# A change to a kernel

A Trainium2 kernel in raw Bass. Each change is traced through the code before it is run; then its result is given, and at the end why.

## The inputs

From the reference program:

~~~python
kernel_name = 'mk_seq_preln_d1_jaxref_r8_18ed53'
~~~

The reference program's inputs, by name, type and shape:

~~~text
L0_attn_x: float32 [4, 512, 128]
L0_attn_W_kqv: float32 [128, 384]
L0_attn_m: float32 [16, 1, 1]
L0_ffn_Wqkv: float32 [6, 128, 3072]
L0_ffn_q_scale: float32 [6, 64]
L0_ffn_k_scale: float32 [6, 64]
L0_ffn_Wo: float32 [6, 1024, 128]
L0_ffn_ln_g: float32 [6, 128]
L0_ffn_ln_b: float32 [6, 128]
L0_ffn_W1: float32 [6, 128, 682]
L0_ffn_b1: float32 [6, 682]
L0_ffn_W2: float32 [6, 341, 128]
L0_ffn_b2: float32 [6, 128]
~~~

## The kernel

This version passes the check below. Parts that the changes do not touch are left out, as marked.

~~~python
from contextlib import ExitStack
import numpy as np
import concourse.bass as bass
from concourse import mybir
F32 = mybir.dt.float32
F32R = mybir.dt.float32r
BF16 = mybir.dt.bfloat16
ALU = mybir.AluOpType
ACT = mybir.ActivationFunctionType
AX_X = mybir.AxisListType.X
P = 128
SEQS, TOK, D = 4, 512, 128
CHUNKS = TOK // P
HEADS = 16
GLOBAL_DIM = D // HEADS
GROUP = 4
SLOT = P // GROUP
MAX_ROW = 3 * GLOBAL_DIM + 4
GROUPS = SEQS * GROUP
# ... lines 20 to 22 left out
DEPTH = 6
DIM_HEAD = 64
INNER = HEADS * DIM_HEAD
PAIRS = INNER // P
WINDOW = 32
BLOCKS = TOK // WINDOW
QK_SCALE = 8.0
FFN = int(D * 4 * 2 / 3)
FFN_TILES = [(j * P, min(P, FFN - j * P)) for j in range(-(-FFN // P))]
NF = len(FFN_TILES)
BODIES = DEPTH * SEQS
HALVES = 2 * BODIES
LN_EPS = 1e-5
MASKED = -1e30
NORM_SHIFT = 20
# ... lines 38 to 43 stand in the diff
    t = np.arange(TOK, dtype=np.float32)
    freqs = t[:, None] * inv_freq[None, :]
    freqs = np.concatenate([freqs, freqs], -1)
    base = ((half + np.float32(0.4 * DIM_HEAD)) / np.float32(1.4 * DIM_HEAD)).astype(np.float32)
    power = ((t - TOK // 2) / np.float32(WINDOW // 2)).astype(np.float32)
    scale = base[None, :] ** power[:, None]
    scale = np.concatenate([scale, scale], -1).astype(np.float32)
    sign = np.where(np.arange(DIM_HEAD) < DIM_HEAD // 2, -1.0, 1.0).astype(np.float32)
# ... lines 52 to 58 stand in the diff
def shape_constants():
    i = np.arange(P)[:, None]
    causal = np.where(np.arange(P)[None, :] <= i, 0.0, MASKED)
    part = np.arange(P)
# ... lines 63 to 85 left out
    mean = np.full((P, P), 1.0 / D, np.float32)
# ... lines 87 to 89 left out
    squares = np.concatenate([eye, mean, in_head, in_pair], 1)
# ... lines 91 to 101 left out
    cols = np.stack([to_q * low_q, low_k, to_q * (real - 2 * low_q), real - 2 * low_k, q_m_hi, q_m_lo,
                     -1.0 * k_m_hi, -1.0 * k_m_lo,
                     np.full(P, LN_EPS), np.full(P, 2.0 ** -64), np.full(P, 0.5 * NORM_SHIFT * np.log(2.0)),
                     np.zeros(P)], 1).astype(np.float32)
# ... lines 106 to 108 left out
def build_program(nc, x, w_kqv, m, w_qkv, q_scale, k_scale, w_o, ln_g, ln_b, w_1, b_1, w_2, b_2,
                  rotary, masks, blocks, wide, out):
    with ExitStack() as ctx:
        def sb(name, shape, dt=F32):
            return ctx.enter_context(nc.sbuf_tensor(name, shape, dt))
        def sem(name):
            return ctx.enter_context(nc.semaphore(name))
        ring = [ctx.enter_context(nc.psum_tensor(f"ring{i}", [P, 2, 512], F32)) for i in range(3)]
# ... lines 117 to 128 left out
        in_head, in_pair = (wide_sb[:, 2 * P + i * SLOT:2 * P + (i + 1) * SLOT] for i in range(2))
        q_pos = wide_sb[:, SQUARES:SQUARES + TOK]
        k_pos = wide_sb[:, SQUARES + TOK:SQUARES + 2 * TOK]
        def const(i, rows=P):
# ... lines 133 to 139 stand in the diff
        x_tok = sb("x_tok", [P, SEQS * CHUNKS, D])
        state = sb("state", [P, SEQS * TOK])
        w_hi = sb("w_hi", [P, 2, PAIRS, P], F32R)
# ... lines 143 to 148 left out
        w2_sb = sb("w2_sb", [P, NF, D])
        xs_parts = sb("xs_parts", [P, 4, TOK], F32R)
        x_flat = x_tok[:].rearrange("p c d -> p (c d)")
# ... lines 152 to 172 stand in the diff
        sq_f = y_f = gates[:, 1, :]
# ... lines 174 to 184 stand in the diff
        m_lo = sq_flat[:, 0:GROUP]
        m_cols = sq_flat[:, 16:16 + 4 * GROUP]
# ... lines 187 to 200 stand in the diff
            "p (i r q) -> p i r q", i=3, r=GROUP)
        ka = [w1_hi[:, 0:TOK], w1_lo[:, 0:TOK], y_hi, y_lo]
        x_rows = nc.dram_tensor("x_rows", (P, SEQS * TOK), F32, kind="Internal").ap()
        r_rows = nc.dram_tensor("r_rows", (2, 8, TOK), F32, kind="Internal").ap()
# ... lines 205 to 211 left out
        s_par = sem("params_loaded")
# ... lines 213 to 215 left out
        s_w = sem("qk_split")
        s_wv = sem("v_weights_loaded")
        s_xst = sem("x_stored")
# ... lines 219 to 221 left out
        v0 = sem("dve_setup")
        s_wo = sem("wo_loaded")
        s_w1 = sem("w1_loaded")
        s_w1s = sem("w1_split")
        s_w2 = sem("w2_loaded")
        s_traw = sem("tables_loaded")
        s_tab = sem("tables_scaled")
# ... lines 229 to 251 left out
        a_inv = sem("g_sums_inverted")
        a_oe = sem("g_heads_normed")
        a_x1 = sem("g_x_residual")
        a_yt = sem("g_y_turned")
        a_state = sem("g_state_ready")
        s_xr = sem("x_shift_loaded")
        s_xc = sem("x_shift_high")
# ... lines 259 to 267 stand in the diff
        s_r = sem("rnorm")
        s_rd = sem("rnorm_stored")
        s_rb = sem("rnorm_spread")
        s_fin = sem("qk_final")
        s_v = sem("v_projected")
        s_ve = sem("v_out")
        s_cp = sem("qk_out")
        s_s = sem("rounded_scores")
        s_mx = sem("max_ready")
        s_tm = sem("max_turned")
        s_nm = sem("max_rows_ready")
        s_st = sem("turned_scores")
# ... lines 280 to 286 left out
        s_oe = sem("attended_out")
        s_nrm = sem("o_feat_ready")
        f_wo = sem("f_wo")
# ... lines 290 to 303 left out
        f_w2 = sem("f_w2")
# ... lines 305 to 318 left out
        PLACE = {step: at for at, step in enumerate(RING)}
# ... lines 320 to 331 left out
        TURNS = turn_order()
# ... lines 333 to 336 left out
        HALF = D // 2
        def some(value):
            return not (isinstance(value, int) and value <= 0)
# ... lines 340 to 343 left out
        def _(sp):
# ... lines 345 to 354 left out
            def load_pair(l, pair):
                sp.dma_start(w_raw[:, pair % 2, :, :],
                             w_qkv[l, :, :].rearrange("d (t n) -> d t n", t=3)[:, 0:2, pair * P:(pair + 1) * P]
                             ).then_inc(s_raw[pair % 2], 16)
            def load_values(l, a):
                at = 2 * INNER + a * INNER // 2
                sp.dma_start(wv_sb[:, 4 * a:4 * a + 4, :],
                             w_qkv[l, :, at:at + INNER // 2].rearrange("d (p n) -> d p n", p=4)).then_inc(s_wv, 16)
            def load_tables(l, par):
                sp.dma_start(tab_sb[:, par * 4 * TOK:(par + 1) * 4 * TOK], rotary.rearrange("p i t -> p (i t)")
                             ).then_inc(s_traw, 16)
            def load_wo(l):
                sp.dma_start(wo_sb[:], w_o[l, :, :].rearrange("(a p) n -> p a n", p=P)).then_inc(s_wo, 16)
            def load_w1(l, par):
                sp.dma_start(tab_sb[:, par * 4 * TOK:par * 4 * TOK + 2 * FFN], w_1[l, :, :]).then_inc(s_w1, 16)
            def load_w2(l):
                sp.dma_start(w2_sb[:, 0:NF - 1, :], w_2[l, 0:(NF - 1) * P, :].rearrange("(a p) n -> p a n", p=P)
                             ).then_inc(s_w2, 16)
                sp.dma_start(w2_sb[0:FFN_TILES[-1][1], NF - 1, :], w_2[l, (NF - 1) * P:FFN, :]).then_inc(s_w2, 16)
            def shifted_input(g, s):
                if some(g - 1):
                    sp.wait_ge(s_v, PAIRS * (g - 1))
                    sp.wait_ge(s_xs, g - 1)
                sp.wait_ge(f_x, 1 if g < SEQS else g - 2)
# ... lines 379 to 401 stand in the diff
                if some(n - 1):
                    sp.wait_ge(s_ib, 32 * (n - 1))
                sp.dma_start(inv_rows[a, :, :], inv_sums[0:P:8, :]).then_inc(s_id, 16)
            def spread_inverses(n, a):
                if some(n):
                    sp.wait_ge(s_nrm, 2 * n)
                sp.wait_ge(s_id, 16 * (n + 1))
                for h in range(2):
                    sp.dma_start(inv_all[DIM_HEAD * h:DIM_HEAD * (h + 1), :, :, :].rearrange("p a b t -> p (a b) t"),
                                 inv_rows[a, 8 * h:8 * h + 8, :].partition_broadcast(DIM_HEAD)).then_inc(s_ib, 16)
            def body(l, s, par, first, last):
                g = SEQS * l + s
                l_next = l + 1 if s == SEQS - 1 and not last else None
# ... lines 415 to 453 stand in the diff
            load_tables(0, 0)
            load_values(0, 0)
            load_values(0, 1)
            for pair in range(PAIRS):
                if pair >= 2:
                    sp.wait_ge(s_w, pair - 1)
                load_pair(0, pair)
            with nc.allow_non_contiguous_dma("per-feature parameters, once"):
                for i, src in enumerate((q_scale, k_scale)):
                    cols = src.rearrange("l d -> d l")
# ... lines 464 to 471 stand in the diff
                    for j, (at, n) in enumerate(FFN_TILES):
                        sp.dma_start(b1_sb[0:n, k * NF + j, :], b_1[:, off + at:off + at + n].rearrange("l d -> d l")
                                     ).then_inc(s_par, 16)
            load_wo(0)
            load_w2(0)
            load_w1(0, 1)
# ... lines 478 to 496 stand in the diff
                for c in range(CHUNKS):
                    i = s * CHUNKS + c
# ... lines 499 to 505 stand in the diff
            pool.memset(m_col[:], 0.0).then_inc(s_zero, 1)
            def split_pair(l, pair):
                pool.wait_ge(s_raw[pair % 2], 16 * (PAIRS // 2 * l + pair // 2 + 1))
                hi, lo = w_hi[:, :, pair, :], w_lo[:, :, pair, :]
                raw = w_raw[:, pair % 2, :, :].rearrange("p t (h a j) -> p t h a j", h=2, a=2)
                hi, lo = (part.rearrange("p t (h j a) -> p t h a j", h=2, a=2) for part in (hi, lo))
                for a in range(2):
                    one = pool.tensor_tensor(hi[:, :, :, a, :], raw[:, :, :, a, :],
                                             zero.unsqueeze(2).unsqueeze(3).to_broadcast([P, 2, 2, DIM_HEAD // 2]), ALU.add)
                one.then_inc(p_hi, 1)
                pool.wait_ge(p_hi, PAIRS * l + pair + 1)
                for a in range(2):
                    one = pool.tensor_tensor(lo[:, :, :, a, :], raw[:, :, :, a, :], hi[:, :, :, a, :].bitcast(F32),
# ... lines 519 to 528 stand in the diff
                for u in range(2):
                    dst = o_feat[:, 4 * a + 2 * u:4 * a + 2 * u + 2, :].rearrange("p g (q t) -> p g q t", q=2)
                    pool.tensor_tensor(dst, dst, inv_all[:, :, 2 * u:2 * u + 2, :].rearrange("p q g t -> p g q t"),
                                       ALU.mult).then_inc(s_nrm, 1)
            def shifted_parts(g, s):
                raw, hi, lo = x_shift[:, s % 2, :], xs_parts[:, 2 * (s % 2), :], xs_parts[:, 2 * (s % 2) + 1, :]
                pool.wait_ge(s_xr, 32 * (g + 1))
                if some(g - 1):
                    pool.wait_ge(s_p, PAIRS * (g - 1))
                pool.tensor_tensor(hi, raw, zero.to_broadcast([P, TOK]), ALU.add).then_inc(s_xc, 1)
                pool.wait_ge(s_xc, g + 1)
                pool.tensor_tensor(lo, raw, hi.bitcast(F32), ALU.subtract).then_inc(s_xs, 1)
            def split_w1(l, par):
                pool.wait_ge(s_w1, 16 * (l + 1))
                if some(l):
                    pool.wait_ge(f_h, 2 * NF * SEQS * l)
                raw = tab_sb[:, par * 4 * TOK:par * 4 * TOK + 2 * FFN]
                pool.tensor_tensor(w1_hi[:], raw, zero.to_broadcast([P, 2 * FFN]), ALU.add).then_inc(p_w1, 1)
                pool.wait_ge(p_w1, l + 1)
                pool.tensor_tensor(w1_lo[:], raw, w1_hi[:].bitcast(F32), ALU.subtract).then_inc(s_w1s, 1)
# ... lines 549 to 574 stand in the diff
                            scale_tables(l + 1, 1 - par)
            pool.wait_ge(s_const, 16 * CONST_LOADS)
            def split_group(g, k):
                j = 2 * g + k
                pool.wait_ge(a_hi, j + 1)
                pool.tensor_tensor(part_hi[:], part_hi[:], (add_q, add_k)[k][:, g % GROUP, :], ALU.add).then_inc(a_mix, 1)
# ... lines 581 to 585 left out
            pool.wait_ge(s_par, 16 * PARAM_LOADS)
# ... lines 587 to 603 left out
        def _(pe):
# ... lines 605 to 753 left out
            def project(g, a, par, i):
                m = 8 * g + 4 * a + i
                pair = 4 * a + i
                pe.wait_ge(s_w, PAIRS * (g // SEQS) + pair + 1)
                if pair == 0:
# ... lines 759 to 774 stand in the diff
                mm.then_inc(s_n2, 1)
            def value_tile(g, a, par, t):
                n = 2 * g + a
                if t == 0:
                    pe.wait_ge(s_wv, 16 * (2 * (g // SEQS) + a + 1))
                    if isinstance(n, int) and n == 1:
                        pe.wait_ge(s_ln, 2)
                    elif some(n - 1):
                        pe.wait_ge(s_lns, n - 1)
# ... lines 784 to 795 stand in the diff
                        mm = pe.matmul(N_BANK[SLOT * pair:SLOT * (pair + 1), j * P:(j + 1) * P],
                                       x_shift[:, par, at:at + WINDOW], wv_sb[:, 4 * a + pair, :], start=True, stop=True)
                mm.then_inc(s_v, 1)
            def max_scores(n, a, u):
                if u == 0:
                    pe.wait_ge(s_fin, 2 * n + 2)
                if some(n):
                    pe.wait_ge(s_oe, 2 * n - 1 + u)
                dst = ring[1 + u]
# ... lines 805 to 807 left out
                for pair in range(2):
                    for i in range(CHUNKS):
                        for c in range(4):
                            for h in range(2):
# ... lines 812 to 814 left out
                                at = pair * 2 * P + i * 2 * WINDOW
                                q0, k0 = 2 * WINDOW * w + 1, 2 * WINDOW * (w - 1) + 1 + 2 * skip
                                mm = pe.matmul(dst[SLOT * c:SLOT * (c + 1), h, at + skip:at + 2 * WINDOW],
                                               rot16[rows, a, 2 * u + pair, 0, q0:q0 + 2 * WINDOW - 1:2],
                                               rot16[rows, a, 2 * u + pair, 1, k0:k0 + 2 * (2 * WINDOW - skip) - 1:2],
                                               start=False, stop=(pair == 1 and i == CHUNKS - 1), skip_group_check=True)
                mm.then_inc(s_s, 1)
# ... lines 822 to 828 stand in the diff
                    mm = pe.matmul(N_BANK[MAX_ROWS:MAX_ROWS + 8, i * P:(i + 1) * P],
                                   neg_max[:, i:i + 29:CHUNKS], eye16, start=True, stop=True)
                mm.then_inc(s_tm, 1)
            def turned_scores(n, a, e):
                if e == 0:
                    pe.wait_ge(s_nm, n + 1)
                dst = ring[1 + e]
                for h in range(2):
                    pe.matmul(dst[:, h, :], pick[e][h], key_rows[0:MAX_ROWS + 8, :], start=True, stop=False,
                              skip_group_check=True)
                for j in range(e, BLOCKS, 2):
                    at, wide_ = WINDOW * j, queries(j, e)
                    for pair in range(GROUP):
                        for h in range(2):
                            rows = slice(DIM_HEAD * h, DIM_HEAD * (h + 1))
                            mm = pe.matmul(dst[SLOT * pair:SLOT * (pair + 1), h, at:at + wide_],
                                           rot[rows, a, pair, 1, at:at + WINDOW], rot[rows, a, pair, 0, at:at + wide_],
                                           start=False, stop=(j + 2 >= BLOCKS), skip_group_check=True)
                mm.then_inc(s_st, 1)
# ... lines 848 to 854 stand in the diff
                    for t in range(4):
                        q = (t % 2) * TOK // 2
                        mm = pe.matmul(N_BANK[SLOT * t:SLOT * (t + 1), 0:TOK // 2], in_pair,
                                       probs[:, e, t // 2, q:q + TOK // 2], start=(e == 0), stop=(e == 1))
                mm.then_inc(s_sm, 1)
            def attend_local(n, a, e):
                if e == 0:
                    pe.wait_ge(s_ve, 4 * (n + 1))
                for j in range(e, BLOCKS, 2):
                    at, wide_ = WINDOW * j, queries(j, e)
# ... lines 865 to 874 left out
            def ffn_parts(f):
# ... lines 876 to 906 left out
                def down():
# ... lines 908 to 912 left out
                    mm.then_inc(f_w2, 1)
                return {"wo0": out_proj(0), "wo1": out_proj(1), "mean": mean, "var": var, "g0": up(0), "g1": up(1),
                        "g2": up(2), "v0": up(3), "v1": up(4), "v2": up(5), "down": down}
            def nothing():
                pass
            def body(g, par, new=True, old=True, last=False):
                mine = ffn_parts(g - 1) if new else {}
                late = ffn_parts(g - 2) if old else {}
                for a in range(2):
# ... lines 922 to 975 stand in the diff
            project(0, 0, 0, 1)
            value_tile(0, 0, 0, 1)
            norm2(0, 0)
# ... lines 979 to 989 left out
            late, mine = ffn_parts(BODIES - 2), ffn_parts(BODIES - 1)
# ... lines 991 to 1003 left out
        def _(act):
# ... lines 1005 to 1076 left out
                if grp == 1 and s > 0:
                    rstd_of("y", s - 1)
            state_out(SEQS - 1)
            def squares(n, i):
                m = 4 * n + i
                act.wait_ge(s_p, m + 1)
                if some(2 * n + i // 2):
                    act.wait_ge(s_n2, 2 * n + i // 2)
                act.activation(sq[:, i % 2, :, :], ring[0][:], ACT.Square).then_inc(s_sq, 1)
            def rnorm(c):
# ... lines 1087 to 1092 stand in the diff
                act.activation(r_norm[:], r_norm[:], ACT.Exp, bias=const(C_SHIFT), scale=-0.5).then_inc(s_r, 1)
            def value_out(n, a, t):
                act.wait_ge(s_v, 4 * n + t + 1)
                if t == 0 and some(n - 1):
                    act.wait_ge(s_o, n - 1)
                act.activation(v_sb[:, a, t * TOK:(t + 1) * TOK], N_BANK[:], ACT.Copy).then_inc(s_ve, 1)
            def max_rows(n):
                act.wait_ge(s_tm, n + 1)
                if some(n):
                    act.wait_ge(s_st, 2 * n)
                act.activation(key_rows[MAX_ROWS:MAX_ROWS + 8, :], N_BANK[MAX_ROWS:MAX_ROWS + 8, :], ACT.Copy
                               ).then_inc(s_nm, 1)
            def exps(n, e):
                act.wait_ge(s_st, 2 * n + e + 1)
                if e == 0 and some(n):
                    act.wait_ge(s_o, n)
                act.activation(probs[:, e, :, :], ring[1 + e][:], ACT.Exp).then_inc(s_e, 1)
# ... lines 1110 to 1139 left out
            def attended_out(n, g, a, u):
                if u == 0:
                    act.wait_ge(s_o, n + 1)
                    if a == 0 and some(g):
                        act.wait_ge(f_wo, g)
                act.activation(o_feat[:, 4 * a + 2 * u:4 * a + 2 * u + 2, :], ring[1 + u][:], ACT.Copy
                               ).then_inc(s_oe, 1)
            def nothing():
                pass
            def body(g, new=True, old=True, first=False, last=False):
                mine = ffn_parts(g - 1) if new else {}
                late = ffn_parts(g - 2) if old else {}
# ... lines 1152 to 1194 stand in the diff
                if i % 2 == 1:
                    rnorm(i // 2)
            body(0, new=False, old=False, first=True)
            body(1, old=False)
            for g in range(2, BODIES - 1):
                body(g)
            body(BODIES - 1, last=True)
# ... lines 1202 to 1208 stand in the diff
        @block.vector
        def _(dve):
            dve.memset(wq_pad[:], 0.0).then_inc(v0, 1)
            dve.memset(wk_pad[:], 0.0).then_inc(v0, 1)
            dve.wait_ge(s_const, 16 * CONST_LOADS)
            dve.wait_ge(v0, 2)
            dve.tensor_copy(blocks_flat, blocks_raw)
            dve.tensor_copy(mask_sb[:], mask_raw).then_inc(v0, 1)
            n = GLOBAL_DIM
            for w, at in ((wq_pad, P), (wk_pad, 0)):
                for k in range(3):
                    dst = w.rearrange("p (h r) -> p h r", r=SLOT)[:, :, k * n:(k + 1) * n]
# ... lines 1221 to 1322 left out
            def rope(g, a, i):
                n = 2 * g + a
                m = 4 * n + i
# ... lines 1326 to 1338 stand in the diff
                                  tab_sb[:, at:at + 2 * TOK], ALU.mult).then_inc(s_cos, 1)
            def final(n, a, c):
# ... lines 1341 to 1347 stand in the diff
                    dve.wait_ge(s_tm, n)
                dve.wait_ge(s_s, 2 * n + u + 1)
                dve.tensor_reduce(neg_max[:, 16 * u:16 * (u + 1)],
                                  ring[1 + u][:].rearrange("p h (g k) -> p (h g) k", k=2 * WINDOW),
                                  AX_X, ALU.max, negate=True).then_inc(s_mx, 1)
            def ffn_parts(f):
                l = f // SEQS
                at = (f % SEQS) * TOK
                def mid():
                    dve.wait_ge(f_wo, f + 1)
                    dve.tensor_tensor(x_mid[:], F_BANK[:], state[:, bass.ds(at, TOK)], ALU.add).then_inc(f_mid, 1)
# ... lines 1359 to 1385 left out
                def residual():
                    dve.wait_ge(f_w2, f + 1)
                    dve.scalar_tensor_tensor(out=state[:, bass.ds(at, TOK)], in0=F_BANK[:],
                                             scalar=vecs[:, 2, bass.ds(l, 1)], in1=x_mid[:],
                                             op0=ALU.add, op1=ALU.add).then_inc(f_x, 1)
                return {"mid": mid, "centre": centre, "norm": norm, "p0": product(0), "p1": product(1),
                        "p2": product(2), "residual": residual}
            def nothing():
                pass
            def body(g, new=True, old=True, last=False):
                mine = ffn_parts(g - 1) if new else {}
                late = ffn_parts(g - 2) if old else {}
                for a in range(2):
# ... lines 1399 to 1427 stand in the diff
            dve.wait_ge(s_par, 16 * PARAM_LOADS)
            dve.wait_ge(a_state, SEQS)
            dve.wait_ge(s_xst, 16)
            dve.memset(x_shift[HALF:P, :, 0:1], 0.0).then_inc(f_x, 1)
# ... lines 1432 to 1439 left out
            late, mine = ffn_parts(BODIES - 2), ffn_parts(BODIES - 1)
# ... lines 1441 to 1467 left out
~~~

## The check

Each version is built for the chip and then run in the instruction-level simulator with its race detector on. The run must end, and the outputs must be finite and agree with the reference within bounds. A version can fail by a data race, a semaphore race, a deadlock, NaN or inf, wrong values, a read of memory that it has not written, or a refusal by the build. The simulator fills memory that was never written with NaN and refuses most reads of bytes that still belong to an earlier tile.

## Change 1, to the kernel above

~~~diff
--- before.py
+++ after.py
@@ -38,6 +38,7 @@
 NORM_CAP = 1e12
 LN_EXP = "natural_log_exp_and_others"
 MAX_ROWS = 64
+SWAP = [i + 1 - 2 * (i % 2) for i in range(SLOT)]
 def rotary_constants():
     half = np.arange(0, DIM_HEAD, 2, dtype=np.float32)
     inv_freq = (1.0 / np.float32(10000.0) ** (half / DIM_HEAD)).astype(np.float32)
@@ -52,7 +53,6 @@
     inv = np.float32(1.0) / scale
     tables = [np.cos(freqs) * scale * np.float32(QK_SCALE), np.sin(freqs) * sign * scale * np.float32(QK_SCALE),
               np.cos(freqs) * inv, np.sin(freqs) * sign * inv]
-    tables[1::2] = [np.roll(x, DIM_HEAD // 2, axis=1) for x in tables[1::2]]
     tables = [x.reshape(TOK, 2, DIM_HEAD // 2).transpose(0, 2, 1).reshape(TOK, DIM_HEAD) for x in tables]
     tables = [tables[i] for i in (0, 2, 1, 3)]
     return np.stack([np.concatenate([x.T, x.T], 0) for x in tables], 1).astype(np.float32)
@@ -133,7 +133,7 @@
             return wide_sb[0:rows, SQUARES + 2 * TOK + i:SQUARES + 2 * TOK + i + 1]
         zero = const(C_ZERO)
         tab_sb = sb("tab_sb", [P, 2 * 4 * TOK])
-        scales = sb("scales", [P, 2, DEPTH])
+        scales = sb("scales", [P, 4, DEPTH])
         vecs = sb("vecs", [P, 3, DEPTH])
         b1_sb = sb("b1_sb", [P, 2 * NF, DEPTH])
         m_col = sb("m_col", [P, GROUP])
@@ -152,21 +152,19 @@
         x_shift = x_flat[:, 0:2 * TOK].rearrange("p (a t) -> p a t", a=2)
         v_sb = sb("v_sb", [P, 2, GROUP * TOK])
         sq = sb("sq", [P, 2, 2, TOK])
-        sin_raw = sb("sin_raw", [P, 2, TOK])
-        raw = [sin_raw[:], x_flat[:, 2 * TOK:4 * TOK].rearrange("p (a t) -> p a t", a=2)]
-        t_sin = sb("t_sin", [P, 2, TOK])
+        swapped = [sb(f"swapped{i}", [P, 2, TOK]) for i in range(2)]
         rot = sb("rot", [P, 2, GROUP, 2, TOK])
         x_out = rot[:].rearrange("p a g i t -> p (a g i t)")[:, 0:SEQS * TOK].rearrange("p (c d) -> p c d", d=D)
         rot16 = rot[:].bitcast(BF16)
         probs = sb("probs", [P, 2, 2, TOK])
-        r_all = sb("r_all", [P, 4, TOK])
-        r_norm = sb("r_norm", [P, TOK])
+        r_all = sb("r_all", [P, 2, 4, TOK])
+        r_norm = x_flat[:, 2 * TOK:3 * TOK]
         neg_max = sb("neg_max", [P, 2 * 4 * CHUNKS], BF16)
         inv_all = sb("inv_all", [P, 2, GROUP, TOK // 2])
         inv_sums = sb("inv_sums", [P, TOK // 2])
         o_feat = sb("o_feat", [P, PAIRS, TOK])
         gates = sb("gates", [P, NF, TOK])
-        x_mid = sb("x_mid", [P, TOK])
+        x_mid = x_flat[:, 3 * TOK:4 * TOK]
         y_parts = sb("y_parts", [P, 2, TOK], F32R)
         y_hi, y_lo = y_parts[:, 0, :], y_parts[:, 1, :]
         x_sh = gates[:, 0, :]
@@ -174,11 +172,11 @@
         rstd_f, x_cen = q_pos, k_pos
         mask_raw = gates[:].rearrange("p a t -> p (a t)")[:, 0:MASKS]
         blocks_raw = state[:, 0:3 * TOK]
-        wkqv_sb = sin_raw[:, 0, 0:3 * P]
+        wkqv_sb = swapped[0][:, 0, 0:3 * P]
         wq_pad = o_feat[:, 0, :]
         wk_pad = o_feat[:, 1, :]
         add_q = o_feat[:, 2:2 + GROUP, :]
-        add_k = r_all
+        add_k = r_all[:, 0, :, :]
         qa = xs_parts
         m_round = sb("m_round", [P, GROUP], F32R)
         sq_flat = sq[:].rearrange("p a b t -> p (a b t)")
@@ -187,14 +185,14 @@
         stats = sq_flat[:, TOK:TOK + CHUNKS * 6].rearrange("p (c k) -> p c k", k=6)
         mean_var = sq_flat[:, 2 * TOK:2 * TOK + CHUNKS * 2].rearrange("p (c k) -> p c k", k=2)
         rstd = sq_flat[:, 3 * TOK:3 * TOK + CHUNKS]
-        x_nrm = x_mid[:, :].rearrange("p (c d) -> p c d", c=CHUNKS)
+        x_nrm = r_all[:, 1, 0, :].rearrange("p (c d) -> p c d", c=CHUNKS)
         probs_flat = probs[:].rearrange("p a b t -> p (a b) t")
         xn_t = [probs_flat[:, 0, :], probs_flat[:, 1, :]]
         part_hi = probs_flat[:, 2, :]
         scaled = probs_flat[:, 3, :]
         inv_flat = inv_all[:].rearrange("p a b t -> p (a b t)")
         v_slots = [[o_feat[:, 6, :], o_feat[:, 7, :], gates[:, 0, :], gates[:, 1, :]],
-                   [t_sin[:, 0, :], t_sin[:, 1, :], gates[:, 2, :], inv_flat[:, 0:TOK]]]
+                   [swapped[1][:, 0, :], swapped[1][:, 1, :], gates[:, 2, :], inv_flat[:, 0:TOK]]]
         row_max = inv_flat[:, TOK:3 * TOK].rearrange("p (b c k) -> p b c k", b=2, c=CHUNKS)
         o_group = inv_flat[:, 3 * TOK:4 * TOK]
         pt_glob = rot[:].rearrange("p a g i t -> p (a g i t)")[:, 0:3 * GROUP * TOK].rearrange(
@@ -259,9 +257,9 @@
         s_xs = sem("xs_ready")
         s_p = sem("qk_projected")
         s_sq = sem("qk_squared")
-        s_sin = sem("qk_times_sin")
+        s_sw = sem("halves_swapped")
+        s_sin = sem("swapped_times_sin")
         s_cos = sem("qk_times_cos")
-        s_swap = sem("halves_swapped")
         s_rot = sem("qk_rotated")
         s_n2 = sem("norm2")
         s_ln = sem("norm_ln")
@@ -379,23 +377,17 @@
                 at = s * TOK
                 sp.dma_start(x_shift[0:HALF, s % 2, :], state[0:HALF, at:at + TOK]).then_inc(s_xr, 16)
                 sp.dma_start(x_shift[HALF:P, s % 2, 1:TOK], state[HALF:P, at:at + TOK - 1]).then_inc(s_xr, 16)
-            def swap_halves(m):
-                sp.wait_ge(s_sin, m + 1)
-                if some(m):
-                    sp.wait_ge(s_rot, m)
-                for a in range(2):
-                    sp.dma_start(t_sin[a:P - 1 + a:2, :, :], sin_raw[1 - a:P - a:2, :, :]).then_inc(s_swap, 16)
             def store_norms(c, k):
                 sp.wait_ge(s_r, c + 1)
                 if some(c - 1):
                     sp.wait_ge(s_rb, 32 * (c - 1))
                 sp.dma_start(r_rows[k, :, :], r_norm[0:P:SLOT // 2, :]).then_inc(s_rd, 16)
             def spread_norms(c, k):
-                if some(c):
-                    sp.wait_ge(s_fin, c)
+                if some(c - 1):
+                    sp.wait_ge(s_fin, c - 1)
                 sp.wait_ge(s_rd, 16 * (c + 1))
                 for h in range(2):
-                    sp.dma_start(r_all[DIM_HEAD * h:DIM_HEAD * (h + 1), :, :],
+                    sp.dma_start(r_all[DIM_HEAD * h:DIM_HEAD * (h + 1), k, :, :],
                                  r_rows[k, h:8:2, :].partition_broadcast(DIM_HEAD)).then_inc(s_rb, 16)
             def store_inverses(n, a):
                 sp.wait_ge(s_inv, n + 1)
@@ -415,39 +407,38 @@
                 for a in range(2):
                     n = 2 * g + a
                     nxt = not (last and s == SEQS - 1 and a == 1)
-                    for i in range(4):
-                        if i == 2 and nxt:
-                            store_norms(2 * n + 2, 0)
-                        if nxt:
-                            swap_halves(4 * n + 4 + i)
-                        if i == 0 and not (first and s == 0 and a == 0):
-                            spread_inverses(n - 1, 1 - a)
-                        if i == 2 and nxt:
-                            spread_norms(2 * n + 2, 0)
-                        if a == 0 and i == 2 and not (last and s == SEQS - 1):
-                            shifted_input(g + 1, (s + 1) % SEQS)
-                        if l_next is not None:
-                            if i == 0:
-                                sp.wait_ge(s_v, 8 * SEQS * l + 28 + 4 * a)
-                                load_values(l_next, a)
+                    if l_next is not None:
+                        sp.wait_ge(s_v, 8 * SEQS * l + 28 + 4 * a)
+                        load_values(l_next, a)
+                        for i in range(2):
                             sp.wait_ge(s_w, PAIRS * l_next + 4 * a + i - 1)
                             load_pair(l_next, 4 * a + i)
-                        if s == 0 and not first and a == 1 and i == 0:
-                            sp.wait_ge(f_wo, SEQS * l)
-                            load_wo(l)
-                        if s == 1 and not first and a == 0 and i == 3:
-                            sp.wait_ge(s_cos, 8 * SEQS * l)
-                            load_w1(l, 1 - par)
-                        if s == 1 and not first and a == 1 and i == 0:
-                            sp.wait_ge(f_w2, SEQS * l)
-                            load_w2(l)
-                        if s == 1 and not last and a == 1 and i == 2:
-                            sp.wait_ge(s_w1s, l + 1)
-                            load_tables(l + 1, 1 - par)
+                    if nxt:
+                        store_norms(2 * n + 2, 0)
+                        spread_norms(2 * n + 2, 0)
+                    if a == 1 and g + 2 < BODIES:
+                        shifted_input(g + 2, (s + 2) % SEQS)
+                    if s == 0 and not first and a == 1:
+                        sp.wait_ge(f_wo, SEQS * l)
+                        load_wo(l)
+                    if s == 1 and not first and a == 0:
+                        sp.wait_ge(s_rot, 8 * SEQS * l)
+                        load_w1(l, 1 - par)
+                    if s == 1 and not first and a == 1:
+                        sp.wait_ge(f_w2, SEQS * l)
+                        load_w2(l)
+                    if s == 1 and not last and a == 1:
+                        sp.wait_ge(s_w1s, l + 1)
+                        load_tables(l + 1, 1 - par)
+                    if l_next is not None:
+                        for i in range(2, 4):
+                            sp.wait_ge(s_w, PAIRS * l_next + 4 * a + i - 1)
+                            load_pair(l_next, 4 * a + i)
                     if nxt:
                         store_norms(2 * n + 3, 1)
                         spread_norms(2 * n + 3, 1)
                     store_inverses(n, a)
+                    spread_inverses(n, a)
             def layer(l, par, first=False, last=False):
                 for s in range(SEQS):
                     body(l, s, par, first, last)
@@ -464,8 +455,10 @@
                     for h in range(2):
                         base = h * DIM_HEAD
                         for a in range(2):
-                            sp.dma_start(scales[base + a:base + DIM_HEAD - 1 + a:2, i, :],
-                                         cols[a * DIM_HEAD // 2:(a + 1) * DIM_HEAD // 2, :]).then_inc(s_par, 16)
+                            for k in range(2):
+                                b = a if k == 0 else 1 - a
+                                sp.dma_start(scales[base + b:base + DIM_HEAD - 1 + b:2, 2 * k + i, :],
+                                             cols[a * DIM_HEAD // 2:(a + 1) * DIM_HEAD // 2, :]).then_inc(s_par, 16)
                 for i, src in enumerate((ln_g, ln_b, b_2)):
                     sp.dma_start(vecs[:, i, :], src.rearrange("l d -> d l")).then_inc(s_par, 16)
                 for k, off in enumerate((FFN, 0)):
@@ -478,19 +471,15 @@
             sp.wait_ge(a_state, SEQS)
             sp.dma_start(x_rows, x_flat).then_inc(s_xst, 16)
             shifted_input(0, 0)
-            swap_halves(0)
-            swap_halves(1)
+            shifted_input(1, 1)
             store_norms(0, 0)
-            swap_halves(2)
             spread_norms(0, 0)
-            swap_halves(3)
             store_norms(1, 1)
             spread_norms(1, 1)
             layer(0, 0, first=True)
             for l in range(1, DEPTH - 1):
                 layer(l, l % 2)
             layer(DEPTH - 1, 1, last=True)
-            spread_inverses(HALVES - 1, 1)
             sp.wait_ge(s_st, 2 * HALVES)
             sp.dma_start(x_out.rearrange("p c d -> p (c d)"), x_rows).then_inc(s_xre, 16)
             for s in range(SEQS):
@@ -499,7 +488,7 @@
                     sp.wait_ge(o_e, i + 1)
                     sp.dma_start(out[s, c * P:(c + 1) * P, :], x_out[:, i, :]).then_inc(s_out, 16)
             sp.wait_ge(s_out, 16 * SEQS * CHUNKS)
-        PARAM_LOADS = 8 + 3 + 2 * NF
+        PARAM_LOADS = 16 + 3 + 2 * NF
         CONST_LOADS = 4 + 4
         @block.gpsimd
         def _(pool):
@@ -519,10 +508,16 @@
                                              ALU.subtract)
                 one.then_inc(s_w, 1)
             def add(m, par, i):
+                l = m // (PAIRS * SEQS)
+                sin = tab_sb[:, (l % 2) * 4 * TOK + 2 * TOK:(l % 2) * 4 * TOK + 4 * TOK].rearrange("p (i t) -> p i t", i=2)
+                part, dst = swapped[m % 2][:], rot[:, par, i, :, :]
+                if m % (PAIRS * SEQS) == 0:
+                    pool.wait_ge(s_tab, l + 1)
+                pool.wait_ge(s_sw, m + 1)
+                pool.tensor_tensor(part, part, sin, ALU.mult).then_inc(s_sin, 1)
+                pool.wait_ge(s_sin, m + 1)
                 pool.wait_ge(s_cos, m + 1)
-                pool.wait_ge(s_swap, 32 * (m + 1))
-                dst = rot[:, par, i, :, :]
-                pool.tensor_tensor(dst, dst, t_sin[:], ALU.add).then_inc(s_rot, 1)
+                pool.tensor_tensor(dst, dst, part, ALU.add).then_inc(s_rot, 1)
             def scale_out(n, g, a):
                 pool.wait_ge(s_ib, 32 * (n + 1))
                 pool.wait_ge(s_oe, 2 * n + 2)
@@ -549,26 +544,25 @@
             def scale_tables(l, par):
                 pool.wait_ge(s_traw, 16 * (l + 1))
                 tables = tab_sb[:, par * 4 * TOK:(par + 1) * 4 * TOK].rearrange("p (i t) -> p i t", i=4)
-                for k in range(2):
-                    one = pool.tensor_tensor(tables[:, k:4:2, :], tables[:, k:4:2, :],
-                                             scales[:, k, bass.ds(l, 1)].unsqueeze(2).to_broadcast([P, 2, TOK]), ALU.mult)
+                for k in range(4):
+                    one = pool.tensor_tensor(tables[:, k, :], tables[:, k, :],
+                                             scales[:, k, bass.ds(l, 1)].to_broadcast([P, TOK]), ALU.mult)
                 one.then_inc(s_tab, 1)
             def body(l, s, par, first, last):
                 g = SEQS * l + s
                 for a in range(2):
                     n = 2 * g + a
                     nxt = not (last and s == SEQS - 1 and a == 1)
+                    if a == 0 and not (last and s == SEQS - 1):
+                        shifted_parts(g + 1, (s + 1) % SEQS)
                     for i in range(4):
                         if nxt:
                             add(4 * n + 4 + i, 1 - a, i)
                         if s == SEQS - 1 and not last:
                             pool.wait_ge(s_p, PAIRS * g + 4 * a + i + 1)
                             split_pair(l + 1, 4 * a + i)
-                        if i == 1 and not (first and s == 0 and a == 0):
+                        if i == 0 and not (first and s == 0 and a == 0):
                             scale_out(n - 1, g, 1 - a)
-                        if a == 0 and not (last and s == SEQS - 1):
-                            if i == 3:
-                                shifted_parts(g + 1, (s + 1) % SEQS)
                         if s == 1 and a == 1 and i == 0:
                             split_w1(l, 1 - par)
                         if s == 2 and a == 1 and i == 0 and not last:
@@ -759,16 +753,19 @@
                     pe.wait_ge(s_xs, g + 1)
                 if some(m):
                     pe.wait_ge(s_cos, m)
+                    pe.wait_ge(s_sq, m)
                 xs = (xs_parts[:, 2 * par, :], xs_parts[:, 2 * par + 1, :])
                 for k in range(2):
                     mm = three(bank[k][:], (w_hi[:, k, pair, :], w_lo[:, k, pair, :]), xs)
                 mm.then_inc(s_p, 1)
             def norm2(n, c):
                 pe.wait_ge(s_sq, 4 * n + 2 * c + 2)
-                if c == 0:
-                    pe.wait_ge(s_ve, 4 * n + 2)
+                if n == 0:
+                    pe.wait_ge(s_ve, 2 * c + 2)
+                elif c == 0:
+                    pe.wait_ge(s_nm, n)
                 else:
-                    pe.wait_ge(s_ve, 4 * n + 4)
+                    pe.wait_ge(s_ve, 4 * n + 3)
                 for t in range(4):
                     mm = pe.matmul(N_BANK[SLOT * t:SLOT * (t + 1), :], in_head, sq[:, t // 2, t % 2, :],
                                    start=True, stop=True)
@@ -784,12 +781,11 @@
                 elif t == 1:
                     pe.wait_ge(s_ve, 4 * n + 1)
                 elif t == 2:
-                    if some(n):
-                        pe.wait_ge(s_nm, n)
-                    else:
-                        pe.wait_ge(s_ln, 1)
+                    pe.wait_ge(s_ln, 2 * n + 1)
+                elif n == 0:
+                    pe.wait_ge(s_ve, 3)
                 else:
-                    pe.wait_ge(s_ve, 4 * n + 3)
+                    pe.wait_ge(s_ln, 2 * n + 2)
                 for j in range(4):
                     for pair in range(GROUP):
                         at = WINDOW * (4 * t + j)
@@ -822,7 +818,7 @@
             def turn_max(n, last):
                 pe.wait_ge(s_mx, 2 * n + 2)
                 if not last:
-                    pe.wait_ge(s_ln, 2 * n + 3)
+                    pe.wait_ge(s_ve, 4 * n + 6)
                 else:
                     pe.wait_ge(s_lns, n)
                 for i in range(CHUNKS):
@@ -848,7 +844,7 @@
             def sum_probs(n, last):
                 pe.wait_ge(s_e, 2 * n + 2)
                 if not last:
-                    pe.wait_ge(s_ln, 2 * n + 4)
+                    pe.wait_ge(s_ve, 4 * n + 8)
                 else:
                     pe.wait_ge(s_nm, n + 1)
                 for e in range(2):
@@ -922,54 +918,46 @@
                     n = 2 * g + a
                     end = last and a == 1
                     gn, an, parn = (g, 1, par) if a == 0 else (g + 1, 0, 1 - par)
+                    def step(first, second):
+                        (late.get(first, nothing) if a == 0 else mine.get(second, nothing))()
                     if not end:
                         project(gn, an, parn, 0)
                         value_tile(gn, an, parn, 0)
-                    if a == 0:
-                        late.get("v0", nothing)()
-                    else:
-                        mine.get("mean", nothing)()
+                    step("v0", "mean")
                     max_scores(n, a, 0)
                     if not end:
                         project(gn, an, parn, 1)
-                    if a == 0:
-                        late.get("v1", nothing)()
                     max_scores(n, a, 1)
                     if not end:
                         value_tile(gn, an, parn, 1)
-                    if a == 0:
-                        late.get("v2", nothing)()
-                    else:
-                        mine.get("var", nothing)()
+                    step("", "var")
+                    if not end:
+                        project(gn, an, parn, 2)
+                    turn_max(n, end)
+                    step("v1", "")
+                    turned_scores(n, a, 0)
+                    step("v2", "")
                     if not end:
                         norm2(n + 1, 0)
-                    turn_max(n, end)
-                    if not end:
-                        project(gn, an, parn, 2)
-                    turned_scores(n, a, 0)
-                    if a == 0:
-                        late.get("down", nothing)()
-                    if not end:
+                        project(gn, an, parn, 3)
                         value_tile(gn, an, parn, 2)
                     turned_scores(n, a, 1)
                     if not end:
-                        project(gn, an, parn, 3)
+                        norm2(n + 1, 1)
+                    step("down", "g0")
+                    if not end:
+                        value_tile(gn, an, parn, 3)
                     if a == 0:
                         mine.get("wo0", nothing)()
                     else:
-                        mine.get("g0", nothing)()
-                    if not end:
-                        value_tile(gn, an, parn, 3)
-                        norm2(n + 1, 1)
+                        mine.get("g1", nothing)()
                     sum_probs(n, end)
                     attend_local(n, a, 0)
                     if a == 0:
                         mine.get("wo1", nothing)()
                     else:
-                        mine.get("g1", nothing)()
+                        mine.get("g2", nothing)()
                     attend_local(n, a, 1)
-                    if a == 1:
-                        mine.get("g2", nothing)()
             pe.wait_ge(a_state, SEQS)
             project(0, 0, 0, 0)
             value_tile(0, 0, 0, 0)
@@ -1087,6 +1075,8 @@
                 act.wait_ge(s_n2, c + 1)
                 if some(c):
                     act.wait_ge(s_rd, 16 * c)
+                else:
+                    act.wait_ge(s_xst, 16)
                 act.activation(r_norm[:], N_BANK[:], ACT.Ln, bias=const(C_TINY), scale=float(2 ** NORM_SHIFT)
                                ).then_inc(s_ln, 1)
                 act.wait_ge(s_ln, c + 1)
@@ -1152,43 +1142,36 @@
                 for a in range(2):
                     n = 2 * g + a
                     end = last and a == 1
+                    def step(first_, second):
+                        (late.get(first_, nothing) if a == 0 else mine.get(second, nothing))()
                     if not (first and a == 0):
                         attended_out(n - 1, g, 1 - a, 0)
+                        attended_out(n - 1, g, 1 - a, 1)
                     if not end:
                         squares(n + 1, 0)
-                    if not (first and a == 0):
-                        attended_out(n - 1, g, 1 - a, 1)
-                    if a == 0:
-                        late.get("g2", nothing)()
-                    if not end:
                         value_out(n + 1, 1 - a, 0)
-                    if a == 0:
-                        late.get("gelu", nothing)()
+                    step("gelu", "square")
                     if not end:
                         squares(n + 1, 1)
-                    if a == 1:
-                        mine.get("square", nothing)()
-                    if not end:
                         value_out(n + 1, 1 - a, 1)
+                    step("", "rstd")
+                    max_rows(n)
+                    if not end:
+                        squares(n + 1, 2)
+                    exps(n, 0)
+                    if not end:
                         rnorm(2 * n + 2)
-                    max_rows(n)
-                    if not end:
-                        squares(n + 1, 2)
-                    if a == 1:
-                        mine.get("rstd", nothing)()
-                    exps(n, 0)
-                    if not end:
+                        squares(n + 1, 3)
                         value_out(n + 1, 1 - a, 2)
-                        squares(n + 1, 3)
                     exps(n, 1)
-                    if a == 1:
-                        mine.get("g0", nothing)()
+                    if not end:
+                        rnorm(2 * n + 3)
+                    step("", "g0")
                     if not end:
                         value_out(n + 1, 1 - a, 3)
-                        rnorm(2 * n + 3)
+                    step("", "g1")
                     invert_sums(n)
-                    if a == 1:
-                        mine.get("g1", nothing)()
+                    step("", "g2")
             for i in range(4):
                 squares(0, i)
                 value_out(0, 0, i)
@@ -1202,7 +1185,6 @@
             late, mine = ffn_parts(BODIES - 2), ffn_parts(BODIES - 1)
             attended_out(HALVES - 1, BODIES - 1, 1, 0)
             attended_out(HALVES - 1, BODIES - 1, 1, 1)
-            late["g2"]()
             late["gelu"]()
             for key in ("square", "rstd", "g0", "g1", "g2", "gelu"):
                 mine[key]()
@@ -1326,13 +1308,12 @@
                 l = g // SEQS
                 if a == 0 and i == 0:
                     dve.wait_ge(s_tab, l + 1)
-                dve.wait_ge(s_sq, m + 1)
-                if some(m):
-                    dve.wait_ge(s_swap, 32 * m)
+                dve.wait_ge(s_p, m + 1)
+                if some(m - 1):
+                    dve.wait_ge(s_rot, m - 1)
                 at = (l % 2) * 4 * TOK
                 both = ring[0][:].rearrange("p a t -> p (a t)")
-                dve.tensor_tensor(sin_raw[:].rearrange("p a t -> p (a t)"), both,
-                                  tab_sb[:, at + 2 * TOK:at + 4 * TOK], ALU.mult).then_inc(s_sin, 1)
+                dve.stream_shuffle(swapped[m % 2][:].rearrange("p a t -> p (a t)"), both, SWAP).then_inc(s_sw, 1)
                 if i == 0 and some(n - 1):
                     dve.wait_ge(s_st, 2 * n - 2)
                 dve.tensor_tensor(rot[:, a, i, :, :].rearrange("p a t -> p (a t)"), both,
@@ -1341,7 +1322,7 @@
                 dve.wait_ge(s_rb, 32 * (2 * n + c + 1))
                 dve.wait_ge(s_rot, 4 * n + 2 * c + 2)
                 dst = rot[:, a, 2 * c:2 * c + 2, :, :].rearrange("p g i t -> p (g i) t")
-                dve.scalar_tensor_tensor(out=dst, in0=r_all[:], scalar=NORM_CAP, in1=dst, op0=ALU.min, op1=ALU.mult
+                dve.scalar_tensor_tensor(out=dst, in0=r_all[:, c, :, :], scalar=NORM_CAP, in1=dst, op0=ALU.min, op1=ALU.mult
                                          ).then_inc(s_fin, 1)
             def maxima(n, u):
                 if u == 0 and some(n):
@@ -1399,29 +1380,25 @@
                     n = 2 * g + a
                     end = last and a == 1
                     gn, an = (g, 1) if a == 0 else (g + 1, 0)
+                    def step(first, second):
+                        (late.get(first, nothing) if a == 0 else mine.get(second, nothing))()
+                    final(n, a, 1)
                     if not end:
                         rope(gn, an, 0)
-                    final(n, a, 1)
-                    if a == 0:
-                        late.get("p0", nothing)()
-                    else:
-                        mine.get("centre", nothing)()
+                    step("", "centre")
+                    maxima(n, 0)
                     if not end:
                         rope(gn, an, 1)
-                    maxima(n, 0)
-                    if a == 0:
-                        late.get("p1", nothing)()
                     maxima(n, 1)
-                    if a == 0:
-                        late.get("p2", nothing)()
+                    step("p0", "")
                     if not end:
                         rope(gn, an, 2)
-                    if a == 0:
-                        late.get("residual", nothing)()
-                    else:
-                        mine.get("norm", nothing)()
+                    step("p1", "norm")
+                    step("p2", "")
                     if not end:
                         rope(gn, an, 3)
+                    step("residual", "")
+                    if not end:
                         final(n + 1, 1 - a, 0)
                     if a == 0:
                         mine.get("mid", nothing)()
~~~

### Trace

1. The diff, in order.
 - SWAP is a 32-entry neighbour swap. The sin tables lose their roll. `scales` grows to four columns.
 - `sin_raw` and `t_sin` become `swapped[0..1]`. `r_all` gets two slots. `r_norm` and `x_mid` move into `x_flat`. `add_k`, `x_nrm`, `wkqv_sb` and `v_slots` move with them.
 - `s_sw` replaces `s_swap`.
 - SP: `swap_halves` is gone, `spread_norms` waits one step less, `shifted_input` runs two bodies ahead, `spread_inverses` moves to the same trip.
 - Pool: `add` multiplies by sin itself, and `scale_tables` makes four multiplies.
 - PE: `project` gains `s_sq`, and the N_BANK waits and order change.
 - ACT: `rnorm` gains `s_xst`, and the body is reordered.
 - DVE: `rope` waits `s_p`, not `s_sq`, and shuffles. The body is reordered.

2. Values. Before, partition p got raw[p^1] times the rolled table stored at p^1, which is the unrolled value for p. Now `swapped[p] = raw[p^1]`, multiplied by the unrolled table at p. The scale must belong to feature p^1: `b = a if k == 0 else 1 - a` puts half a on the opposite partition in columns 2 and 3. Table order is cos q, cos k, sin q, sin k, matching `scales[:, k]` for k = 0..3. PARAM_LOADS: 2*2*2*2 = 16. The arithmetic agrees.

3. Is `swapped` protected? rope(m) waits `s_rot >= m-1`, so add(m-2), the last reader of slot m%2, is finished. Pool waits `s_sw >= m+1`, then `s_sin >= m+1` before reading its own product, then `s_cos >= m+1`. Closed for m = 0, 1, 2 and every later m.

4. The table half. Pool now reads sin late. `load_w1(l, 1-par)` overwrites layer l-1's half and waits `s_rot` for 8*4*l = 32l, that is every add of layer l-1, each of which follows its `s_cos`. Closed.

5. Aliases in `x_flat`. The x_rows store reads all 2048 columns. ACT's first r_norm write waits `s_xst >= 16`, and DVE waits `s_xst` before its main loop and so before `mid`. r_norm rewrites wait `s_rd >= 16c`. x_shift takes columns 0..1023, r_norm 1024..1535, x_mid 1536..2047: disjoint.

6. `r_all` slots. spread(c) writes slot c%2, whose last reader is final number c-2, and `s_fin >= c-1` covers it. r_rows[k] is reused after `s_rb >= 32(c-1)`, covering spread c-2. Closed.

7. Input prefetch. In body g, a=1, `shifted_input(g+2)` waits `s_v >= 8(g+1)`, `s_xs >= g+1` and `f_x >= g` (1 while g+2 < 4). Value tiles for half 2g+1 run in body g, a=0, and residual(g-2) gives f_x = g there. The data is safe and the waits are reachable.

8. Does s_xr mix increments? `shifted_input(0,0)` and `(1,1)` go out back to back, four DMAs and 64 in all, while `shifted_parts(0)` waits 32. The Trainium skill's DMA page says completion is not FIFO per issuing engine and that two in-flight DMAs sharing a semaphore can meet a wait early. That is a real exposure. The same holds for s_rb, now with two spreads possible in flight. The base has a comparable shape: `load_values(0, 0)` and `load_values(0, 1)` share s_wv and PE waits 16 for the first, with no printed wait between. So the check may count one queue's DMAs in order. The suspicion remains at moderate weight.

9. N_BANK, with N = n+1:
 - value 0 after s_lns; value 1 after s_ve 4N+1;
 - turn_max after s_ve 4n+6 = 4N+2;
 - norm2(N,0) after s_nm N; value 2 after s_ln 2N+1;
 - norm2(N,1) after s_ve 4N+3; value 3 after s_ln 2N+2;
 - sum_probs after s_ve 4n+8 = 4N+4.
 Each names the preceding reader. For n = 0: norm2(0,0) waits s_ve 2, value 2 waits s_ln 1, value 3 waits s_ve 3, norm2(0,1) waits s_ve 4. All reachable.

10. Deadlock walk.
 - PE project(N,2) needs squares(N,1), which follows value_out 0 and gelu/square.
 - ACT squares(N,2) needs norm2(N,0), which PE issues after turned_scores(n,0), which needs max_rows(n), earlier on ACT.
 - PE v2 precedes norm2; its bank release p1 follows rope 2, which needs only project(N,2) and add(4N).
 - project(N,3) needs cos from rope 2 and squares 2.
 - ACT rnorm(2N+1) needs store_norms(2N), issued on SP once rnorm(2N) is done.
 - SP pairs 2 and 3 wait for splits of pairs 4a and 4a+1, behind add(4N) and add(4N+1).
 - spread_inverses(n) needs scale_out(n-1), at i=0 of the same trip.
 No cycle appears. The F_BANK sequence v0 v1 v2 down wo0 wo1, then mean var g0 g1 g2, is unchanged.

11. Space. `swapped` equals the two removed buffers. r_all adds 8 KiB, and the two aliases return 4. Growth is 4 KiB plus 48 bytes; several allocations are left out, so no total can be formed. Some risk.

12. Removed wait in rope. Before: `dve.wait_ge(s_sq, m + 1)` preceded both DVE reads of `ring[0]`, so ACT's `act.activation(sq..., ring[0][:], ACT.Square)` had finished reading. Now the wait is `dve.wait_ge(s_p, m + 1)`, and ACT's squares(m) also starts on `s_p >= m+1`. At m = 0 both become ready on the same increment: DVE stream_shuffle reads both banks across 128 partitions while ACT reads the same. Is there another order? `s_rot >= m-1` says nothing of squares(m), and `s_n2` on ACT names earlier norms only. The new `pe.wait_ge(s_sq, m)` orders only PE's next write. Nothing separates the two readers.

13. Does read against read matter? The Trainium skill's PSUM page says two engines on one bank and quadrant at once raise PSUM_COLLISION, a ScalarE read with a VectorE read included, and colliding readers mostly get wrong data. Bytes alone give no write conflict, so a detector looking only for writers would let it go. One that treats bank access as exclusive stops at the first rope.

14. Weighing. Arithmetic, buffer reuse and wait cycles hold. The strongest finding is the unordered ACT/DVE pair on both banks of ring[0], present from m = 0 on; the shared s_xr count is second, space third. The forecast is a PSUM bank conflict reported as a data race, with a sizeable chance that reads alone are tolerated.

Verdict before the run: it fails with a data race (chance of passing: 45 in 100).

### Result

The version failed with a semaphore race.

~~~text
SemaphoreRace: Pool (I-1595) waits for semaphore $147 x_shift_loaded >= 32, which can be met by SP (I-111) (incremented it to 16), SP (I-112) (incremented it to 32) and also by SP (I-114) (incremented it to 48), SP (I-115) (incremented it to 64): on hardware the wait may pass after either.
~~~

## Trying a fix

Step 8 found this: Pool's wait for 32 is `shifted_parts(0)`, I-111 and I-112 are `shifted_input(0, 0)`, and I-114 and I-115 are `shifted_input(1, 1)`. Each issue must follow the earlier counts on its semaphore; `spread_norms` needs the same for `s_rb`, which step 8 also named.

~~~diff
--- before.py
+++ after.py
@@ -375,4 +375,6 @@
                     sp.wait_ge(s_xs, g - 1)
                 sp.wait_ge(f_x, 1 if g < SEQS else g - 2)
+                if some(g):
+                    sp.wait_ge(s_xr, 32 * g)
                 at = s * TOK
                 sp.dma_start(x_shift[0:HALF, s % 2, :], state[0:HALF, at:at + TOK]).then_inc(s_xr, 16)
@@ -387,4 +389,6 @@
                     sp.wait_ge(s_fin, c - 1)
                 sp.wait_ge(s_rd, 16 * (c + 1))
+                if some(c):
+                    sp.wait_ge(s_rb, 32 * c)
                 for h in range(2):
                     sp.dma_start(r_all[DIM_HEAD * h:DIM_HEAD * (h + 1), k, :, :],
~~~

Loads for body g now follow all 32g earlier increments of `s_xr`, and spread c follows all 32c of `s_rb`, so no later increment can stand in for a counted one. SP waits only for transfers it has already issued, so no cycle arises and no buffer grows. The prefetch and the two `r_all` slots stay. The unordered ACT and DVE reads of `ring[0]` remain the main risk, with a hidden second fault behind them. Chance of passing: 66 in 100.

The patched version failed with a data race.

~~~text
PsumBankConflict: PSUM bank conflict (core 0): Activation READ(ring0) and the earlier DVE READ(ring0) both use PSUM bank 0, partitions 0-31, and nothing orders them: the earlier instruction is DVE instruction #320 and engine Activation is only synchronized with DVE instructions through #318. Two engines may not access one 2048-byte PSUM bank within the same 32-partition quadrant at the same time, reads included and whether or not their bytes overlap (here partitions 0-127 on DVE and 0-127 on Activation): the bank is one single-ported RAM per partition and the hardware does not arbitrate. On trn2 the NEFF runs to completion and NRT reports TRAINIUM_NC_ERROR_TYPE_PSUM_COLLISION (NRT_EXEC_COMPLETED_WITH_ERR, code 1004), a colliding read can return corrupted data and a colliding Activation or DVE write is mostly dropped; measured for every pairing of a PE write, an Activation read or write and a DVE read or write in one block, clean across quadrants and across banks. Order the two with a semaphore wait, or put them on different banks. (neuron-cc's scheduler fences such pairs, in a pass c
~~~

### A second try, on top of the first

The first fault is gone; the run now shows one it hid, found in step 12. Both engines read bank 0 of `ring[0]`, the ACT read being `squares`, the DVE read `rope`. Each starts on `s_p >= m + 1`; the message puts the DVE read at #320, Activation synchronized only through #318. Dropping the `s_sq` wait from `rope` set it off. The repair must order the pair. Restoring that wait likely closes a cycle: rope 2 needs squares 2, which waits for norm2(N, 0), behind PE's v2, whose bank likely needs p1, after rope 2. So `squares(n, i)` waits for `s_cos` m + 1, the second and last DVE read of the bank. PE's `s_sq` wait already orders the next `rope` after `squares`.

~~~diff
--- before.py
+++ after.py
@@ -1073,4 +1073,5 @@
                 m = 4 * n + i
                 act.wait_ge(s_p, m + 1)
+                act.wait_ge(s_cos, m + 1)
                 if some(2 * n + i // 2):
                     act.wait_ge(s_n2, 2 * n + i // 2)
~~~

ACT now reads `ring[0]` only after both DVE reads of step m, and PE overwrites it only after both engines. Ropes never wait for the squares of their own step: rope 2 needs project 2 and add(4N), rope 3 needs project 3, p2 and add(4N + 1), so the printed order closes no cycle. The left-out DVE prologue could still order ropes awkwardly, and another bank conflict or value fault may be hidden. These are smaller risks. Chance of passing: 74 in 100.

The patched version passed the check.

The run confirms the two waits on SP and the one in `squares` together; neither SP hunk was tested alone, and the patched version was not run on a chip. The patch cures both faults. It gives up two input loads or norm spreads in flight, and `squares` beside `rope`. "Each issue must follow" and "The repair must order the pair" overstate: separate semaphores, or different banks, would also do. The "likely" cycle rests on left-out lines.

## Why change 1 failed

For g = 1, `some(g - 1)` is false and `f_x >= 1` already holds, so nothing parted the two first loads. In the passing kernel `swap_halves(0)` stood behind `shifted_input(0, 0)`: its `s_sin` wait depends on a projection, hence on `s_xs >= 1` and on Pool's wait having passed. Likewise `spread_norms` waited for `s_fin >= c`, which follows the count of the spread before.

The rule is in the Trainium skill's DMA page: completion is not FIFO per issuing engine, and in-flight DMAs sharing a semaphore can fill a count early. With DMAs sharing a semaphore, an increment that a wait does not count is safe only when ordered after that wait or after the increments that it counts, or when the waiting engine already knows a count that meets the wait.

A chip could be harmed by the first fault too: Pool could split an `x_shift` that has not fully landed. The DMA page reports stale reads of this form on trn2.

The trace in hindsight. Step 8 found the exact place and rule, then went wrong with "So the check may count one queue's DMAs in order." That was inferred from `load_values`, whose acceptance the printed lines do not explain, and the first message refutes it: the check lets the later SP loads meet the wait.

Step 6 said "Closed" after checking only the reuse of the `r_all` slots and of `r_rows`, not whether each count names one spread. `spread_norms(2, 0)` and `spread_norms(3, 1)` can both be in flight, so `s_rb >= 96` was ambiguous for `final(1, 1, 0)`. `store_norms(2, 0)`'s wait for 32 was not: its `s_r >= 3` already follows `norm2(1, 0)`, hence `s_fin >= 2`, hence `final(0, 0, 1)`'s wait for 64.

Steps 12 and 13 were right about `ring[0]`: the second run reported that pair of reads as a data race. The forecast missed only which fault is reported first. In the patched version `squares` waits for `s_cos`, and step 10's point that rope 2 needs only `project(N,2)` and `add(4N)` still holds.

To carry over. When a change prefetches one load further ahead or drops a wait between DMAs on one semaphore, check that the next load's increments come after each consumer's wait or after the increments that it counts. Safe buffer slots do not make the shared count safe. When a wait between two engines on one PSUM bank goes, check reads against reads too.
